# A change to a kernel

A Trainium2 kernel in raw Bass. Each change is traced through the code before it is run; then its result is given, and at the end why.

## The inputs

From the reference program:

~~~python
kernel_name = 'mk_perceiver_d2_seqx_r4_9baca3'
~~~

The reference program's inputs, by name, type and shape:

~~~text
x: float32 [1, 128, 256]
ctx_1024: float32 [1, 12544, 256]
mask_BxSxS2_bf1: bool [1, 128, 12544]
L0_xattn_Wq: float32 [256, 256]
L0_xattn_Wkv: float32 [256, 512]
L0_xattn_Wo: float32 [256, 256]
L0_attn_Wq: float32 [256, 768]
L0_attn_Wk: float32 [256, 768]
L0_attn_Wv: float32 [256, 1536]
L0_attn_Wg: float32 [256, 1536]
L0_attn_Wo: float32 [1536, 256]
L0_attn_conv_q: float32 [768, 4]
L0_attn_conv_k: float32 [768, 4]
L0_attn_conv_v: float32 [1536, 4]
L0_attn_Wgk: float32 [256, 12]
L0_attn_Wb: float32 [256, 12]
L0_attn_b_b: float32 [12]
L0_attn_A_log: float32 [12]
L0_attn_dt_bias: float32 [12]
L0_attn_g_norm_weight: float32 [128]
L0_ffn_router_w: float32 [8, 256]
L0_ffn_router_b: float32 [8]
L0_ffn_expert_w: float32 [8, 256, 256]
L0_ffn_expert_b: float32 [8, 256]
L1_xattn_Wq: float32 [256, 256]
L1_xattn_bq: float32 [256]
L1_xattn_Wk: float32 [256, 256]
L1_xattn_bk: float32 [256]
L1_xattn_Wv: float32 [256, 256]
L1_xattn_bv: float32 [256]
L1_attn_Wqkv: float32 [768, 256]
L1_attn_Wout: float32 [256, 256]
L1_attn_Wgate: float32 [256, 256]
L1_attn_bgate: float32 [256]
L1_attn_decay_param: float32 [16]
L1_ffn_Wg: float32 [256, 8]
L1_ffn_bg: float32 [8]
L1_ffn_We: float32 [8, 256, 256]
L1_ffn_be: float32 [8, 256]
~~~

## The kernel

This version passes the check below. Parts that the changes do not touch are left out, as marked.

~~~python
from contextlib import ExitStack
import concourse.bass as bass
from concourse import mybir
F32 = mybir.dt.float32
BF16 = mybir.dt.bfloat16
U8 = mybir.dt.uint8
ALU = mybir.AluOpType
ACT = mybir.ActivationFunctionType
AX = mybir.AxisListType
P = 128
D = 256
DC = D // P
M = 12544
CT = 7
CH = CT * P
HT = (4, 3)
HW = (HT[0] * P, HT[1] * P)
HO = (0, HW[0])
HCH = CH // 2
NCH = M // CH
# ... lines 21 to 23 left out
TWO_ONES = 1.0 + 127.0 / 65536.0
H0, D0 = 4, 64
S0 = D0 ** -0.5
H1, D1 = 16, 16
S1 = D1 ** -0.5
# ... lines 29 to 31 left out
NJ = len(K_TERM)
KROWS = NJ * D1
KONES = KROWS + 3
VW = H1 * (D1 + 1) + D1 - 1
NH, DK, DV = 12, 64, 128
KB = NH * DK // P
VB = NH * DV // P
CB = 2 * KB + VB
TAPS = 4
GH = 4
NG = NH // GH
# ... lines 43 to 46 left out
def build(nc, a, out):
# ... lines 48 to 50 left out
    def S(name):
        if name not in sems:
            sems[name] = nc.alloc_semaphore(name)
        return sems[name]
# ... lines 55 to 73 left out
    def sb(st, name, shape, dt=F32):
        return st.enter_context(nc.sbuf_tensor(name, shape, dt))
# ... lines 76 to 81 left out
    with ctx:
        psum = ctx.enter_context(nc.psum_tensor("bank", [P, 8, 512], F32))
        bank = [psum[:, i, :] for i in range(8)]
        bankb = [b.bitcast(BF16) for b in bank]
        keep = ctx.enter_context(ExitStack())
        xres = sb(keep, "xres", [P, D])
        ident = sb(keep, "ident", [P, P])
        identb = sb(keep, "identb", [P, P], BF16)
        onesb = sb(keep, "onesb", [P, P], BF16)
        tri = sb(keep, "tri", [P, P])
        below = sb(keep, "below", [P, P])
        mhalf = sb(keep, "mhalf", [P, NH])
        level = sb(keep, "level", [P, len(LEVELS) - 1, P])
        half = sb(keep, "half", [P, 2])
        stats = sb(keep, "stats", [P, 6])
        mv = sb(keep, "mv", [P, 2])
        rstd = sb(keep, "rstd", [P, 1])
        xn = sb(keep, "xn", [P, D])
        hT = sb(keep, "hT", [P, DC, P])
# ... lines 101 to 109 left out
            pool.wait_ge(S(tag + "_var"), 1)
            pool.tensor_scalar(rstd[:], mv[:, 1:2], LN_EPS, None, ALU.add).then_inc(S(tag + "_rstd"), 1)
            pool.wait_ge(S(tag + "_rstd"), nth(tag + "_rstd"))
            pool.tensor_tensor(rstd[:], rstd[:], mhalf[:, 0:1], ALU.pow).then_inc(S(tag + "_rstd"), 1)
            pool.wait_ge(S(tag + "_rstd"), nth(tag + "_rstd"))
        def ln_pe(pe, tag, b):
            pe.wait_ge(S(tag + "_xn"), 1)
            for k in range(DC):
                ins = pe.transpose(bank[b][:, k * P:(k + 1) * P], xn[:, k * P:(k + 1) * P], ident[:])
            ins.then_inc(S(tag + "_xnT"), 1)
        def spin(pe, b, n):
            for _ in range(n):
                pe.matmul(bank[b][:, 0:P], ident[:], ident[:], start=True, stop=True)
        def ln_act(act, tag, b):
            act.wait_ge(S(tag + "_xnT"), 1)
            act.copy(hT[:].rearrange("p k t -> p (k t)"), bank[b][:, 0:D]).then_inc(S(tag + "_hT"), 1)
        WTq = sb(keep, "WTq", [P, DC, D])
        b1 = sb(keep, "b1", [P, 2, DC])
        ew = sb(keep, "ew", [P, E * DC, D])
        rwmoe0 = sb(keep, "rwmoe0", [E, D])
        SQ = 32
        QC = D * SQ // P
        HG = HCH // SQ
        Wv01 = sb(keep, "Wv01", [P, DC, 2, D])
        ctxT0 = sb(keep, "ctxT0", [P, DC, CH])
        ctxA = sb(keep, "ctxA", [P, CH // SQ, QC])
        ctxL = ctxA[:].rearrange("p g c -> p (g c)").rearrange("p (i m) -> p i m", i=DC)
# ... lines 137 to 152 stand in the diff
            if part == 0:
                get(Wc[:, :, 0:KB * P], wcols(a["L0_attn_Wq"]))
                get(Wc[:, :, KB * P:2 * KB * P], wcols(a["L0_attn_Wk"]))
            elif part == 1:
                get(Wc[:, :, 2 * KB * P:], wcols(a["L0_attn_Wv"]))
            elif part == 2:
                get(Wg[:], wcols(a["L0_attn_Wg"]))
            elif part == 3:
                get(Wo[:], wcols(a["L0_attn_Wo"], NH))
            elif part == 4:
                get(Wgb[:, :, 0:NH], wcols(a["L0_attn_Wgk"]))
                get(Wgb[:, :, NH:], wcols(a["L0_attn_Wb"]))
            elif part == 5:
                get(convw[:, 0:KB], wcols(a["L0_attn_conv_q"], KB))
                get(convw[:, KB:2 * KB], wcols(a["L0_attn_conv_k"], KB))
                get(convw[:, 2 * KB:], wcols(a["L0_attn_conv_v"], VB))
            elif part == 6:
                get(gbias[:, 0:NH], a["L0_attn_dt_bias"].partition_broadcast(P))
                get(gbias[:, NH:], a["L0_attn_b_b"].partition_broadcast(P))
                get(nA[:], a["L0_attn_A_log"].partition_broadcast(P))
                get(gnw[:], a["L0_attn_g_norm_weight"].partition_broadcast(P))
        GW_LOADS = 14
        WEIGHT_PARTS = 7
        xa = ExitStack()
        Wo0 = sb(xa, "Wo0", [P, DC, D])
        run0 = sb(xa, "run0", [P, 2, H0])
# ... lines 179 to 203 left out
        v1s = vpair[:, 0:2 * CT * VW].rearrange("p (s t w) -> p s t w", s=2, t=CT)
        ctxM = vpair[:, CT * VW:CT * VW + DC * CH].rearrange("p (i m) -> p i m", i=DC)
        kf = sb(l0, "kf", [P, 2, HW[0]])
        kt3 = [sb(l0, f"kt3{half}", [P, 3, DC, HW[half]], BF16) for half in range(2)]
        raw1 = v0[:, 1].rearrange("p t h d -> p (t h d)")[:, 0:3 * DC * D].rearrange("p (w c d) -> p w c d", w=3, c=DC)
        kscr = [nc.dram_tensor(f"kscr{half}", (NCH, NJ, P, DC, HW[half]), BF16).ap() for half in range(2)]
# ... lines 210 to 213 left out
        NQ = P // SQ
# ... lines 215 to 230 left out
        def load_quarters(eng, tile, m, name):
            rows = m.rearrange("(i t) d -> t i d", t=SQ)
            for j in range(P // SQ):
                eng.dma_start(tile[j * SQ:(j + 1) * SQ], rows[:, :, j * QC:(j + 1) * QC]).then_inc(S(name), 16)
        def load_context(eng, c, s):
            for half in range(2):
                load_quarters(eng, ctx0[s][:, half * HG:(half + 1) * HG], ctx_rows[bass.ds(c * CH + half * HCH, HCH), :],
                              f"ctx0_{s}_{half}")
# ... lines 239 to 246 left out
        def turn_context(dve, k, c, s, n):
            half, i = k // 2, k % 2
            if i == 0:
                dve.wait_ge(S(f"ctx0_{s}_{half}"), 64 * n + 64)
# ... lines 251 to 258 left out
            groups = slice(half * HG, (half + 1) * HG)
# ... lines 260 to 263 left out
        def load_permuted(sp, tile, m, name):
            rows = input_rows(m)
            for j in range(P // SQ):
                sp.dma_start(tile[j * SQ:(j + 1) * SQ], rows[j]).then_inc(S(name), 16)
# ... lines 268 to 284 left out
        def value_ends(pool, s):
            v = v1s[:, s]
            pool.memset(v[:, :, 0:H1 * (D1 + 1)].rearrange("p t (h d) -> p t h d", h=H1)[:, :, :, D1],
                        1.0).then_inc(S("v1_ones"), 1)
            pool.memset(v[:, :, H1 * (D1 + 1):], 0.0).then_inc(S("v1_ones"), 1)
# ... lines 290 to 325 left out
        with nc.Block(no_gpsimd_drain=True) as block:
            @block.gpsimd
            def _(pool):
# ... lines 329 to 363 left out
                def parts(c, k):
                    half, b = k // 2, k % 2
                    kh, f = kt3[half], kf[:, k % 2, 0:HW[half]]
                    pool.wait_ge(S("kvread0"), kv_done(f"J{k}", c))
                    if b == 0:
                        if some(48 * c):
                            pool.wait_ge(S(f"kscr{half}"), 48 * c)
# ... lines 371 to 384 left out
            def _(sp):
# ... lines 386 to 393 left out
                def store_keys(c, half):
                    sp.wait_ge(S("k31"), 4 * c + 2 * half + 2)
                    for j, n in K_RUNS:
                        sp.dma_start(kscr[half][c, j:j + n].rearrange("k p b m -> p k (b m)"),
                                     kt3[half][:, 0:n].rearrange("p k b m -> p k (b m)")).then_inc(S(f"kscr{half}"), 16)
# ... lines 399 to 409 left out
                for b in range(DC):
                    sp.dma_start(b1[:, 1, b:b + 1],
                                 a["L1_xattn_bk"][b * P:(b + 1) * P].rearrange("(h d one) -> d h one", d=D1, one=1),
# ... lines 413 to 427 left out
                for half in range(2):
                    sp.wait_ge(S(f"kscr{half}"), 48 * NCH)
                    sp.wait_ge(S(f"vscr_{half}"), 16 * ((LATE + 1 - half) // 2))
            @block.tensor
            def _(pe):
# ... lines 433 to 437 left out
                def side(op, c, s, n):
# ... lines 439 to 456 left out
                    elif op[0] == "J":
# ... lines 458 to 463 left out
                        for i in range(DC):
                            ins = pe.matmul(bank[kv_bank(op, s)][:, 0:HW[half]], WTk[:, i, b * P:(b + 1) * P],
                                            turned_context(c)[:, i, HO[half]:HO[half] + HW[half]], start=(i == 0), stop=(i == DC - 1))
                        ins.then_inc(S("kv0"), 1)
                    elif op[0] == "S":
# ... lines 469 to 474 left out
                        r = slice(h % 2 * D0, (h % 2 + 1) * D0)
# ... lines 476 to 545 left out
            def _(dve):
                first_vector(dve)
                def side(op, c, s, n):
# ... lines 549 to 566 left out
                    elif op[0] == "W":
                        dve.wait_ge(S("raw1_in"), 144)
                        quarters = raw1.rearrange("p w c (i d) -> p w (c i) d", d=QC)
                        for i in range(DC):
                            for b in range(DC):
                                dve.transpose(WTk[:, i, b * P:(b + 1) * P].rearrange("p (d h) -> p h d", d=D1),
# ... lines 573 to 603 left out
                def turn_exps(c, s, op):
# ... lines 605 to 610 left out
                    rows = sc0[i * SQ:(i + 1) * SQ, s].rearrange("q h (t u m) -> q u h t m", t=CT, u=NQ)
                    dve.transpose(pT0[j * SQ:(j + 1) * SQ, :, :, i * SQ:(i + 1) * SQ].rearrange("m t h q -> m h t q"),
                                  rows[:, j]).then_inc(S("turn0"), 1)
# ... lines 614 to 641 left out
            def _(act):
                first_scalar(act)
                def side(op, c, s, n):
# ... lines 645 to 655 left out
                    elif op[0] == "J":
# ... lines 657 to 662 left out
                        act.activation(kf[:, k % 2, 0:HW[half]], bank[kv_bank(op, s)][:, 0:HW[half]], ACT.Identity,
                                       bias=b1[:, 1, b:b + 1]).then_inc(S("kvread0"), 1)
                    elif op[0] == "V":
# ... lines 666 to 678 left out
                        act.copy(v1s[:, s, k, 0:H1 * (D1 + 1)].rearrange("p (h d) -> p h d", h=H1)[:, :, 0:D1],
                                 bank[kv_bank(op, s)][:, D:2 * D].rearrange("p (h d) -> p h d", h=H1)
# ... lines 681 to 686 left out
                def exps(c, s, half, h):
                    cols = slice(half * HCH, (half + 1) * HCH)
                    act.wait_ge(S("neg0"), c + 1)
                    act.activation(sc0[:, s, h, cols], sc0[:, s, h, cols], ACT.Exp, bias=neg0[:, h:h + 1],
# ... lines 691 to 721 left out
        xpad = sb(gd, "xpad", [P, 2 * KB, P + TAPS - 1])
        cv = sb(gd, "cv", [P, CB, P])
        vp = vpair[:].rearrange("p (k s b t) -> p k s b t", k=TAPS, s=2, b=GH)
# ... lines 725 to 735 left out
        sg = sb(gd, "sg", [P, NH, DV])
# ... lines 737 to 745 left out
        Y = sb(gd, "Y", [P, NH, P // 2])
        Z = sb(gd, "Z", [P, NH, P])
        vt = sb(gd, "vt", [P, NH, DV])
        w = sq
        at = sb(gd, "at", [P, NH, P])
        oh = R
        oT = Ek
        GROUPS = ((KB, 4), (KB + 4, 2), (0, 4), (4, 2), (2 * KB, 4), (2 * KB + 4, 4), (2 * KB + 8, 4))
        GBANK = (0, 1, 2, 3, 6, 5, 6)
        PARTS = (0, 0, 2, 3, 5, 7, 9)
        DB, ZB, XB, SIDE = (4, 5, 6), (7, 0, 1), (4, 2, 3), (5, 6, 5)
        KP = (0, 0, 3)
        EBANK = (5, 6, 5, 6, 4, 2, 3, 4)
        EFREED = {2: 1, 3: 2, 7: 5}
        NL = len(LEVELS) - 2
        HALF = P // 2
        def hb(g):
            return slice(g * GH, (g + 1) * GH)
        def b4(i):
            return bank[i][:].rearrange("p (h t) -> p h t", h=GH)
        def b4c(i):
            return bank[i][:, 0:GH * HALF].rearrange("p (h t) -> p h t", h=GH)
        def rows(half):
            return slice(half * HALF, (half + 1) * HALF)
        def two(i, g):
            return psum[:, i:i + 2, g % 2 * D:(g % 2 + 1) * D].rearrange("p e (j t) -> p e j t", t=P)
        MIDBANK = ((5, 0), (4, 0), (4, D), (5, 0), (7, 0), (7, D), (6, 0))
# ... lines 773 to 779 stand in the diff
                sp.dma_start(ew[:], a["L0_ffn_expert_w"].rearrange("e (c p) d -> p (e c) d", p=P)).then_inc(S("ew0_in"), 16)
                sp.dma_start(rwmoe0[:], a["L0_ffn_router_w"]).then_inc(S("moe0rw_in"), 16)
                sp.wait_ge(S("v1mid"), CT)
# ... lines 783 to 788 stand in the diff
                dve.wait_ge(S("o0step"), nth("o0step"))
                dve.tensor_tensor(rd0[:], acc0[:, :, D0], fl0[:], ALU.mult).then_inc(S("o0step"), 1)
                dve.wait_ge(S("o0step"), nth("o0step"))
                dve.reciprocal(rd0[:], rd0[:]).then_inc(S("o0step"), 1)
                dve.wait_ge(S("o0step"), nth("o0step"))
                dve.tensor_tensor(rd0[:], rd0[:], fl0[:], ALU.mult).then_inc(S("o0step"), 1)
                dve.wait_ge(S("o0step"), nth("o0step"))
                o3 = o0[:].rearrange("p (h d) -> p h d", h=H0)
                dve.tensor_tensor(o3, acc0[:, :, 0:D0], bc(rd0[:], 2, [P, H0, D0]), ALU.mult).then_inc(S("o0"), 1)
                dve.wait_ge(S("o0"), nth("o0"))
                dve.wait_ge(S("x1_psum"), 1)
                dve.tensor_tensor(xres[:], xres[:], bank[6][:, 0:D], ALU.add).then_inc(S("x1"), 1)
                dve.wait_ge(S("x1"), nth("x1"))
                ln_dve(dve, "ln1")
                dve.wait_ge(S("gates_psum"), 1)
                dve.tensor_tensor(gz[:], bank[7][:, 0:2 * NH], gbias[:], ALU.add).then_inc(S("gstep"), 1)
                dve.wait_ge(S("gstep"), nth("gstep"))
                dve.tensor_scalar(gp[:], gz[:, 0:NH], -1.0, None, ALU.mult).then_inc(S("gstep"), 1)
                dve.wait_ge(S("gstep"), nth("gstep"))
                dve.tensor_tensor(ge[:, 0:NH], gz[:, 0:NH], gp[:], ALU.min).then_inc(S("gstep"), 1)
                dve.wait_ge(S("gstep"), nth("gstep"))
                dve.tensor_scalar(ge[:, NH:], gz[:, NH:], -1.0, None, ALU.mult).then_inc(S("ge_in"), 1)
                dve.wait_ge(S("ge_in"), nth("ge_in"))
                dve.tensor_scalar(gp[:], gz[:, 0:NH], 0.0, None, ALU.max).then_inc(S("gstep"), 1)
                dve.wait_ge(S("gstep"), nth("gstep"))
                dve.wait_ge(S("ge"), 1)
                dve.tensor_scalar(ge[:], ge[:], 1.0, None, ALU.add).then_inc(S("ge1"), 1)
# ... lines 816 to 825 left out
                for g in range(2):
                    b0, n = GROUPS[g]
                    dve.wait_ge(S("tap"), g + 1)
                    for j in range(TAPS - 1):
# ... lines 830 to 833 left out
                        if j == TAPS - 2:
# ... lines 835 to 846 left out
                for g in range(NG):
# ... lines 848 to 852 left out
                    for half in range(2):
                        r = rows(half)
                        dve.tensor_tensor(U[r, hb(g)], AT[r, hb(g), r], bc(levelc[r, 0], 1, [HALF, GH, HALF]), ALU.mult
                                          ).then_inc(S("Ustep"), 1)
                    dve.wait_ge(S("Ustep"), 2 * g + 2)
                    dve.tensor_tensor(U[:, hb(g)], U[:, hb(g)], bc(levelc[:, NL + 1], 1, [P, GH, HALF]), ALU.add).then_inc(S("U1"), 1)
                    dve.wait_ge(S("U1"), g + 1)
                    dve.transpose(X[:, hb(g)], U[:, hb(g)]).then_inc(S("X1"), 1)
                def values_rows(g):
                    dve.wait_ge(S("vT"), g + 1)
                    dve.tensor_tensor(vt[:, hb(g)], b4(SIDE[g]), bc(rk[:, hb(g)], 2, [P, GH, P]), ALU.mult).then_inc(S("vt"), 1)
# ... lines 864 to 866 left out
                for n in range(1, NL + 1):
                    for g in range(NG):
                        if n > 1:
                            dve.wait_ge(S("X"), NG * (n - 2) + g + 1)
                            dve.transpose(U[:, hb(g)], X[:, hb(g)]).then_inc(S("U"), 1)
                        dve.wait_ge(S("Zmm"), NG * (n - 1) + g + 1)
                        dve.tensor_tensor(Y[:, hb(g)], b4c(ZB[g]), bc(levelc[:, n], 1, [P, GH, HALF]), ALU.mult).then_inc(S("Z"), 1)
                    if n == 4:
                        dve.wait_ge(S("n2q"), 1)
                        dve.tensor_scalar(tq[:], bank[SIDE[0]][:, 0:NH], 1e-6, DV * LN_EPS * DK, ALU.add, ALU.mult).then_inc(S("tq"), 1)
                    if n == NL:
                        query_rows(2)
                    for g in range(NG):
                        dve.wait_ge(S("XZ"), NG * (n - 1) + g + 1)
# ... lines 881 to 884 left out
                        else:
                            dve.wait_ge(S("U"), NG * (NL - 2) + g + 1)
# ... lines 887 to 891 left out
                for g in range(NG):
                    values_rows(g)
                for g in range(NG):
# ... lines 895 to 899 left out
                def normalised(g):
                    dve.wait_ge(S("og"), g + 1)
                    dve.wait_ge(S("rms"), g + 1)
                    dve.tensor_tensor(oh[:, hb(g)], oh[:, hb(g)], bc(ss[:, hb(g)], 2, [P, GH, DV]), ALU.mult).then_inc(S("on"), 1)
                for g in range(NG):
# ... lines 905 to 908 left out
                    dve.tensor_tensor(oh[:, hb(g)], b4(XB[g]), sg[:, hb(g)], ALU.mult).then_inc(S("og"), 1)
                    if g:
                        normalised(g - 1)
                normalised(NG - 1)
                dve.wait_ge(S("x2_psum"), 1)
                dve.tensor_tensor(xres[:], xres[:], bank[SIDE[0]][:, 0:D], ALU.add).then_inc(S("x2"), 1)
                dve.wait_ge(S("x2"), nth("x2"))
            @block.scalar
            def _(act):
                def tap(g):
                    b0, n = GROUPS[g]
                    act.wait_ge(S("cproj"), g + 1)
                    act.copy(xpad[:, b0:b0 + n, TAPS - 1:], b4(GBANK[g])[:, 0:n])
                    for j in range(n):
                        ins = act.activation(cv[:, b0 + j], bank[GBANK[g]][:, j * P:(j + 1) * P], ACT.Copy,
                                             scale=convw[:, b0 + j, TAPS - 1:TAPS])
                    ins.then_inc(S("tap"), 1)
                def keep_rows(g):
                    b0, n = GROUPS[g]
                    act.wait_ge(S("cproj"), g + 1)
                    act.copy(xpad[:, b0:b0 + n, TAPS - 1:], b4(GBANK[g])[:, 0:n]).then_inc(S("qcopy"), 1)
                def products(g, part):
                    b0, n = GROUPS[g]
                    if part == 0:
                        act.wait_ge(S("cproj"), g + 1)
                        if g >= 4:
                            act.wait_ge(S("convp"), g - 3)
                    for j in range(2 * part, 2 * part + 2):
                        for k in range(TAPS):
                            late, w_ = TAPS - 1 - k, convw[:, b0 + j, k:k + 1]
# ... lines 939 to 944 left out
                def gate(g):
                    act.wait_ge(S("gproj"), g + 1)
                    act.activation(sg[:, hb(g)], b4(SIDE[g]), ACT.Silu).then_inc(S("sg"), 1)
# ... lines 948 to 951 left out
                def take_mid(t, n):
                    b, o = MIDBANK[t]
                    act.wait_ge(S("v1mid_psum"), t + n)
                    act.copy(v1s[:, 0, t:t + n, 0:H1 * (D1 + 1)].rearrange("p t (h d) -> p t h d", h=H1)[:, :, :, 0:D1],
                             bank[b][:, o:o + n * D].rearrange("p (t h d) -> p t h d", t=n, h=H1)).then_inc(S("v1mid"), n)
# ... lines 957 to 978 left out
                for g in range(NG):
# ... lines 980 to 982 left out
                for g in range(NG):
                    act.wait_ge(S("Ek"), g + 1)
                    for h in range(g * GH, (g + 1) * GH):
# ... lines 986 to 989 left out
                act.wait_ge(S("vp_zero"), TAPS - 1)
# ... lines 991 to 995 left out
                for n in range(1, NL):
# ... lines 997 to 1000 left out
                    if n == 2:
                        silu(2, "convp", 1)
                        silu(3, "convp", 2)
# ... lines 1004 to 1007 left out
                    if n == 3:
                        silu(4, "convp", 3)
                        silu(5, "convp", 4)
                    if n == 4:
                        silu(6, "convp", 5)
                for g in range(NG):
                    act.wait_ge(S("wmm"), g + 1)
                    act.copy(w[:, hb(g)], b4(XB[g])).then_inc(S("w"), 1)
                for g in range(NG):
                    act.wait_ge(S("zmm"), g + 1)
                    act.copy(Z[HALF:, hb(g)], b4(ZB[g])[HALF:]).then_inc(S("z"), 1)
                for g in range(NG):
                    act.wait_ge(S("omm"), g + 1)
                    act.activation(Z[:, hb(g)], b4(XB[g]), ACT.Square).then_inc(S("osq"), 1)
                def expert(i):
                    act.wait_ge(S("e0T_psum"), i + 1)
                    act.copy(eT0[:, :, i, :], bank[EBANK[i]][:].rearrange("p (k o) -> p k o", k=DC)).then_inc(S("e0T"), 1)
                for i in range(4):
                    expert(i)
                for g in range(NG):
                    act.wait_ge(S("oT_psum"), g + 1)
                    act.copy(oT[:, hb(g)], b4(ZB[g])).then_inc(S("oT"), 1)
# ... lines 1030 to 1033 left out
            def _(pe):
                def heads(g, b, lhs, rhs, name, transpose=False):
                    for j in range(GH):
                        h = g * GH + j
# ... lines 1038 to 1041 left out
                def blocks(g, b, lhs, rhs, name, width):
                    for j in range(GH):
                        for half in range(2):
                            r, h = rows(half), g * GH + j
# ... lines 1046 to 1055 left out
                def gate(g):
                    for k in range(DC):
                        ins = pe.matmul(bank[SIDE[g]][:], hT[:, k, :], Wg[:, k, g * 512:(g + 1) * 512],
# ... lines 1059 to 1064 left out
                def against_keys(g, b, other, name):
                    for h in range(g * GH, (g + 1) * GH):
                        e, o = h % 2, g % 2 * D + h % GH // 2 * P
# ... lines 1068 to 1070 left out
                def into_rows(g):
                    pe.wait_ge(S("oT"), g + 1)
                    for h in range(g * GH, (g + 1) * GH):
                        ins = pe.matmul(bank[SIDE[0]][:, 0:D], oT[:, h], Wo[:, h], start=(h == 0), stop=(h == NH - 1))
                    if g == NG - 1:
                        ins.then_inc(S("x2_psum"), 1)
# ... lines 1077 to 1111 left out
                for g in range(NG):
# ... lines 1113 to 1116 left out
                    pe.matmul(b4(DB[g]), ident[:], bc(hidden[:], 1, [P, GH, P]), start=True, stop=False)
# ... lines 1118 to 1124 left out
                for g in range(NG):
# ... lines 1126 to 1131 left out
                for n in range(1, NL + 1):
                    for g in range(NG):
                        if n == 1:
                            if g == 1:
                                pe.wait_ge(S("sg"), 1)
                                gate(2)
                            if g == 2:
                                pe.wait_ge(S("sg"), 2)
                                project(4)
                            pe.wait_ge(S("X1"), g + 1)
                        else:
                            pe.wait_ge(S("X"), NG * (n - 2) + g + 1)
# ... lines 1144 to 1151 left out
                    for g in range(NG):
                        pe.wait_ge(S("Z"), NG * (n - 1) + g + 1)
                        if n > 1:
                            pe.wait_ge(S("U"), NG * (n - 2) + g + 1)
# ... lines 1156 to 1159 left out
                    if n == 1:
                        pe.wait_ge(S("sg"), 3)
# ... lines 1162 to 1170 left out
                for g in range(NG):
# ... lines 1172 to 1176 left out
                    heads(g, SIDE[g], lambda h: cv[:, 2 * KB + h], None, "vT", True)
                for g in range(NG):
# ... lines 1179 to 1181 left out
                for g in range(NG):
                    pe.wait_ge(S("w"), g + 1)
                    for j in range(GH):
                        h = g * GH + j
# ... lines 1186 to 1188 left out
                for g in range(NG):
                    pe.wait_ge(S("z"), g + 1)
                    for j in range(GH):
                        h = g * GH + j
# ... lines 1193 to 1195 left out
                for g in range(NG):
                    pe.wait_ge(S("dl"), g + 1)
                    heads(g, XB[g], lambda h: at[:, h], lambda h: w[:, h], "omm")
                def expert(i):
                    if i in (2, 3):
                        pe.wait_ge(S("e0T"), EFREED[i])
                    if EBANK[i] in XB and i < 7:
                        pe.wait_ge(S("og"), XB.index(EBANK[i]) + 1)
# ... lines 1204 to 1207 left out
                    ins.then_inc(S("e0T_psum"), 1)
                pe.wait_ge(S("ew0_in"), 16)
                for i in range(4):
                    expert(i)
                for g in range(NG):
                    pe.wait_ge(S("on"), g + 1)
                    heads(g, ZB[g], lambda h: oh[:, h], None, "oT_psum", True)
# ... lines 1215 to 1219 left out
                into_rows(NG - 1)
            @block.gpsimd
            def _(pool):
                pool.memset(xpad[:, :, 0:TAPS - 1], 0.0).then_inc(S("xpad_zero"), 1)
                pool.tensor_scalar(hidden[:], tri[:], -1.0, 1e4, ALU.add, ALU.mult).then_inc(S("hidden"), 1)
                pool.wait_ge(S("hidden"), 1)
                for half in range(2):
                    r = rows(half)
# ... lines 1228 to 1232 left out
                pool.wait_ge(S("vscr_mid"), 16)
                for j in range(TAPS - 1):
                    pool.memset(vp[:, j, :, :, 0:TAPS - 1 - j].rearrange("p s b t -> p (s b) t"), 0.0).then_inc(S("vp_zero"), 1)
                def add_taps(g):
                    b0, n = GROUPS[g]
                    c, t = cv[:, b0:b0 + n], [vp[:, k, g % 2, 0:n] for k in range(TAPS)]
# ... lines 1239 to 1243 left out
                    pool.tensor_tensor(c, c, t[0], ALU.add).then_inc(S("convp"), 1)
                pool.wait_ge(S("U1"), NG)
# ... lines 1246 to 1252 left out
                pool.tensor_scalar(gnw[:], gnw[:], float(DV) ** 0.5, None, ALU.mult).then_inc(S("gnw"), 1)
                pool.wait_ge(S("gnw"), 1)
                pool.wait_ge(S("sg"), NG)
                pool.tensor_tensor(sg[:], sg[:], bc(gnw[:], 1, [P, NH, DV]), ALU.mult).then_inc(S("sgw"), 1)
                for g in range(NG):
                    pool.wait_ge(S("ss"), 2 * g + 2)
                    pool.tensor_tensor(ss[:, hb(g)], ss[:, hb(g)], mhalf[:, hb(g)], ALU.pow).then_inc(S("rms"), 1)
                spent.extend(name for name in sems if name not in STILL)
# ... lines 1261 to 1263 left out
        gw.close()
        def experts(tag, router, router_rows, router_bias, expert_bias, top, last, loads=None, clears=None, turned=None, x=xres, turn_last=None, rw=None):
# ... lines 1266 to 1316 left out
            def mixture_tensor(pe):
# ... lines 1318 to 1340 left out
                if turn_last:
                    pe.wait_ge(S("e0T"), E)
# ... lines 1343 to 1416 left out
                        dve.tensor_tensor(xres[:], xres[:], bank[2][:, 0:D], ALU.add).then_inc(S(n("step")), 1)
                        dve.wait_ge(S(n("step")), nth(n("step")))
                    dve.wait_ge(S(n("y")), e // 2 + 1 + e // (E - 1))
                    dve.scalar_tensor_tensor(out=xres[:], in0=y_psum(e),
                                                 scalar=wr[:, e:e + 1], in1=xres[:], op0=ALU.mult, op1=ALU.add
                                                 ).then_inc(S(n("step" if e < E - 1 else "x")), 1)
                    if e < E - 1:
                        dve.wait_ge(S(n("step")), nth(n("step")))
                dve.wait_ge(S(n("x")), 1)
            return mo, mixture_sync, mixture_gpsimd, mixture_tensor, mixture_scalar, mixture_vector
        lw = ExitStack()
        lraw = sb(lw, "lraw", [P, 10, D])
        QAT = DC * 10 * P
        OAT = QAT + H1 * P
        lT = home[:, 0:QAT].rearrange("p (k b o) -> p k b o", k=DC, b=10)
        qrows = home[0:KONES, QAT:OAT].bitcast(BF16).rearrange("r (s h q) -> r s h q", s=2, h=H1)
        ots1 = home[:, OAT:OAT + GH * P]
        o1 = home[:, OAT + GH * P:OAT + GH * P + D]
        blk16 = home[:, OAT + GH * P + D:OAT + GH * P + D + P]
        qf = home[:, OAT + GH * P + D + P:OAT + GH * P + 2 * D + P].rearrange("p (b q) -> p b q", b=DC)
        q3 = home[:, OAT + GH * P + 2 * D + P:OAT + GH * P + 2 * D + P + 3 * DC * P // 2].bitcast(BF16).rearrange(
            "p (t b q) -> p t b q", t=3, b=DC)
        dec = sb(lw, "dec", [P, DC])
        bg = sb(lw, "bg", [P, DC])
        xb = ExitStack()
        acc1 = sb(xb, "acc1", [P, H1, D1 + 1])
# ... lines 1443 to 1450 stand in the diff
        dm1 = sb(l1, "dm1", [P, 2, H1])
        f1 = sb(l1, "f1", [P, 2, H1])
        HP = 32
        neg1 = sb(l1, "neg1", [P, H1])
        n31 = sb(l1, "n31", [P, 3, HP], BF16)
        n3T1 = sb(l1, "n3T1", [3 * HP, 2, P], BF16)
        p1 = sb(l1, "p1", [P, PR, GH * P])
# ... lines 1458 to 1470 stand in the diff
                             vscr[c, :, tiles].rearrange("p t w -> p (t w)")).then_inc(S(f"v1_{c % R1}"), 16)
        def l1_loads(sp):
            o = (0, 6, 8, 10)
            for k, name in enumerate(("L1_attn_Wqkv", "L1_attn_Wout", "L1_attn_Wgate")):
                sp.dma_start(lraw[:, o[k]:o[k + 1]], wcols(a[name], o[k + 1] - o[k])).then_inc(S("lraw_in"), 16)
            dp = a["L1_attn_decay_param"].rearrange("(c h) -> c h", c=DC)
            for c in range(DC):
                sp.dma_start(dec[:, c:c + 1], dp[c].unsqueeze(1).to_broadcast([HL // DC, DL]).unsqueeze(2)
                             ).then_inc(S("dec_in"), 16)
# ... lines 1480 to 1487 stand in the diff
            pool.memset(acc1[:], 0.0).then_inc(S("acc1"), 1)
            pool.memset(run1[:], LOWEST).then_inc(S("run1_lowest"), 1)
            value_ones(pool, 1)
        def value_ones(pool, r):
            pool.memset(v1[:, r, :, 0:H1 * (D1 + 1)].rearrange("p t (h d) -> p t h d", h=H1)[:, :, :, D1],
                        1.0).then_inc(S("v1late_ones"), 1)
            pool.memset(v1[:, r, :, H1 * (D1 + 1):], 0.0).then_inc(S("v1late_ones"), 1)
        release(spent)
        v1late = v1[:, 1:3].rearrange("p r t w -> p (r t) w")
        LATES = (LATE, NCH - 1)
        LU = 2 * CT
        LBANK = (4, 5, 7)
        LAFTER = (4, 5, 7, 8, 10, 11, 13, 14, 16, 17, 18, 20)
        LATE_FIRST = 2 + sum(1 for n in LAFTER if n <= H1 + 2)
        NPICK = 4
        PBANK = (4, 5, 6, 7)
        def turn_last_tensor(pe):
            for i in (6, 7):
                for k in range(DC):
                    for c in range(DC):
                        ins = pe.transpose(bank[EBANK[i]][:, (k * DC + c) * P:(k * DC + c + 1) * P],
                                           ew[:, i * DC + c, k * P:(k + 1) * P], ident[:])
                ins.then_inc(S("e0T_psum"), 1)
        def turn_last_scalar(act):
            for i in (6, 7):
                act.wait_ge(S("e0T_psum"), i + 1)
                act.copy(eT0[:, :, i, :], bank[EBANK[i]][:].rearrange("p (k o) -> p k o", k=DC)).then_inc(S("e0T"), 1)
# ... lines 1515 to 1517 left out
        SM1, ST1, OT1 = (0, 2), (4, 5, 6), 7
        LB = (6, 7, 0, 1, 2)
        UNITS = CT * H1 // GH
# ... lines 1521 to 1551 left out
        PRO1 = tuple(("S", 0, h) for h in range(H1)) + (("S", 1, 0), ("S", 1, 1), ("S", 1, 2), ("M", 0, 0)) + tuple(("S", 1, h) for h in range(3, SPLIT))
# ... lines 1553 to 1556 left out
        def krow(h):
            return h % (P // D1) * DC + h // (P // D1)
        def second_sync(sp):
            def rows(c):
                sp.wait_ge(S("n3T1"), c + 1)
                for k in range(3):
                    sp.dma_start(qrows[KROWS + k:KROWS + k + 1, c % 2],
                                 n3T1[k * HP:k * HP + H1, c % 2, :]).then_inc(S(f"mrow1_{c % 2}"), 16)
            def late_weights(sp, part):
                if part == 0:
                    sp.dma_start(ew[:], a["L1_ffn_We"].rearrange("e (c p) d -> p (e c) d", p=P)).then_inc(S("moe1ew_in"), 16)
            gather(sp, 1, 0)
            gather(sp, 1, 1)
            sp.wait_ge(S("qpicked"), NPICK)
            sp.dma_start(qrows[0:KROWS, 1], qrows[0:KROWS, 0]).then_inc(S("qrows_copy"), 16)
# ... lines 1572 to 1576 left out
            rows(0)
            gather(sp, 2, 0)
            gather(sp, 2, 1)
# ... lines 1580 to 1583 left out
            for c in range(NCH):
                if R1 <= c + 2 < NCH:
                    sp.wait_ge(S("st1"), UNITS * c)
                    gather(sp, c + 2, 1)
                    sp.wait_ge(S("pv1"), UNITS * c)
                    fetch_values(sp, c + 2)
                if c + 1 < NCH:
                    rows(c + 1)
                if c + 3 < NCH:
                    sp.wait_ge(S("st1"), UNITS * c + HT[0] * 4)
                    gather(sp, c + 3, 0)
                else:
                    late_weights(sp, c + 3 - NCH)
        def make_picks(pool):
# ... lines 1598 to 1600 left out
            for j in range(NJ):
                pool.tensor_copy(picks[:, :, Q_TERM[j], j * D1:(j + 1) * D1],
                                 identb[:].rearrange("p (l d) -> p l d", d=D1)).then_inc(S("picks"), 1)
        def second_gpsimd(pool):
            def maximum(c):
# ... lines 1606 to 1609 left out
                    pool.wait_ge(S("mt1"), c)
                pool.tensor_scalar(n31[:, 0, 0:H1], run1[:, s], -1.0, None, ALU.mult).then_inc(S("maxstep1"), 1)
                pool.wait_ge(S("maxstep1"), 4 * c + 2)
                pool.tensor_tensor(neg1[:], neg1[:], n31[:, 0, 0:H1], ALU.subtract).then_inc(S("maxstep1"), 1)
                pool.wait_ge(S("maxstep1"), 4 * c + 3)
                pool.tensor_copy(n31[:, 1, 0:H1], neg1[:]).then_inc(S("maxstep1"), 1)
                pool.wait_ge(S("maxstep1"), 4 * c + 4)
                pool.tensor_tensor(n31[:, 2, 0:H1], neg1[:], n31[:, 1, 0:H1], ALU.subtract).then_inc(S("n31"), 1)
                if some(c - 1):
                    pool.wait_ge(S("f1"), c - 1)
                pool.tensor_tensor(dm1[:, s], run1[:, 1 - s], run1[:, s], ALU.subtract).then_inc(S("dm1"), 1)
            def rescale(c):
                pool.wait_ge(S("acc1"), 2 * c + 1)
                pool.wait_ge(S("f1"), c + 1)
                pool.tensor_tensor(acc1[:], acc1[:], bc(f1[:, c % 2, :], 2, [P, H1, D1 + 1]), ALU.mult).then_inc(S("acc1"), 1)
            def block_mask():
                pool.memset(blk16[:], 1.0).then_inc(S("blk16"), 1)
                pool.wait_ge(S("blk16"), nth("blk16"))
                v = blk16[:].rearrange("p (b u) -> p b u", u=DL)
                pool.affine_select(out=v, in_=v, compare_op=ALU.is_ge, fill=0.0, base=0,
                                              pattern=[[-DL, P // DL], [0, DL]], channel_multiplier=1).then_inc(S("blk16"), 1)
                pool.wait_ge(S("blk16"), nth("blk16"))
                pool.affine_select(out=v, in_=v, compare_op=ALU.is_ge, fill=0.0, base=DL - 1,
                                              pattern=[[DL, P // DL], [0, DL]], channel_multiplier=-1).then_inc(S("blk16"), 1)
            make_picks(pool)
            ln_pool(pool, "ln2")
            pool.wait_ge(S("qpick_psum"), NPICK)
# ... lines 1637 to 1656 stand in the diff
            def sm_free(op):
                i = SMPOS[op] - 2
                if i >= 0:
                    kind, c, h = SMSEQ[i]
                    if kind == "S":
                        pe.wait_ge(S("smread1"), H1 * c + h + 1)
                    elif kind == "M":
                        pe.wait_ge(S("n3T1"), c + 1)
                    else:
                        pe.wait_ge(S("acc1"), 2 * c + 3)
            def score(c, h):
                r, b = c % R1, sm_bank(("S", c, h))
                if h == 0:
                    for half in range(2):
                        pe.wait_ge(S(f"krows{half}_{r}"), 16 * GPARTS * (c // R1 + 1))
# ... lines 1672 to 1678 stand in the diff
                sm_free(("M", c, 0))
                pe.transpose(bankb[sm_bank(("M", c, 0))][0:3 * HP, 0:P], n31[:].rearrange("p k h -> p (k h)"),
                             identb[:]).then_inc(S("mt1"), 1)
            def turn(c):
                pe.wait_ge(S("ots1"), c + 1)
                sm_free(("R", c, 0))
                b = sm_bank(("R", c, 0))
                for j in range(4):
                    ins = pe.transpose(bank[b][:, j * P:(j + 1) * P], ots1[:, j * P:(j + 1) * P], ident[:])
                ins.then_inc(S("ob1"), 1)
            def side(kind, c, h):
                if kind == "S":
                    score(c, h)
                elif kind == "M":
                    turn_maximum(c)
                else:
                    turn(c)
            def scores(c, u):
                t, j, g = u // 4, u % 4, UNITS * c + u
                if u == 0:
                    if c == 0:
                        pe.wait_ge(S("krows_ones"), 2)
                    if c == 1:
                        pe.wait_ge(S("krows_ones"), 4)
                        pe.wait_ge(S("qrows_copy"), 16)
                    pe.wait_ge(S(f"mrow1_{c % 2}"), 48 * (c // 2 + 1))
                if some(g - 2):
                    pe.wait_ge(S("exp1"), g - 2)
                half = t // HT[0]
# ... lines 1708 to 1714 stand in the diff
                t, j, g = u // 4, u % 4, UNITS * c + u
                pe.wait_ge(S("exp1"), g + 1)
                if u == 0:
                    if some(c):
                        pe.wait_ge(S("ots1"), c)
                    pe.wait_ge(S(f"v1_{c % R1}"), 32 * (c // R1 + 1))
                for i in range(GH):
                    h = GH * j + i
                    ins = pe.matmul(bank[OT1][32 * i:32 * i + 32, j * P:(j + 1) * P],
                                    v1[:, c % R1, t, h * (D1 + 1):h * (D1 + 1) + 32],
                                    p1[:, g % PR, i * P:(i + 1) * P],
                                    start=(u == 0), stop=(t == CT - 1), skip_group_check=True)
                ins.then_inc(S("pv1"), 1)
            spin(pe, 3, 10)
            ln_pe(pe, "ln2", 4)
            spin(pe, 3, 2)
            pe.wait_ge(S("ln2_hT"), 1)
            for b in range(DC):
                for i in range(DC):
                    ins = pe.matmul(bank[5][:, b * P:(b + 1) * P], WTq[:, i, b * P:(b + 1) * P],
                                    hT[:, i, :], start=(i == 0), stop=(i == DC - 1))
            ins.then_inc(S("q1_psum"), 1)
            pe.wait_ge(S("lraw_in"), 48)
            for i, b in enumerate(LB):
                for k in range(DC):
                    for c in range(2):
                        ins = pe.transpose(bank[b][:, (k * 2 + c) * P:(k * 2 + c + 1) * P],
# ... lines 1742 to 1754 left out
            def pick_rows(i):
                pe.wait_ge(S("lT"), (0, 0, 1, 2)[i])
                for l in range(2):
                    for k in range(3):
                        ins = pe.matmul(bank[PBANK[i]][0:KROWS, l * D:(l + 1) * D], picks[:, 2 * i + l, k, :],
# ... lines 1760 to 1797 left out
        def second_vector(dve):
# ... lines 1799 to 1812 left out
            def largest(c, h):
                b = sm_bank(("S", c, h))
                dve.wait_ge(S("sm1"), H1 * c + h + 1)
# ... lines 1816 to 1823 left out
            def running(c):
                s = c % 2
                dve.wait_ge(S("smread1"), H1 * (c + 1))
# ... lines 1827 to 1829 left out
            def add_values(c):
                dve.wait_ge(S("acc1"), 2 * c + 2)
                dve.wait_ge(S("ob1"), c + 1)
                dve.tensor_tensor(acc1[:], acc1[:],
                                  bank[sm_bank(("R", c, 0))].rearrange("p (h d) -> p h d", h=H1)[:, :, 0:D1 + 1],
                                  ALU.add).then_inc(S("acc1"), 1)
            def side(kind, c, h):
                if kind == "S":
                    largest(c, h)
                    if h == H1 - 1:
# ... lines 1840 to 1858 left out
        def second_scalar(act):
# ... lines 1860 to 1864 left out
            def softmax(c, u):
                g = UNITS * c + u
                act.wait_ge(S("st1"), g + 1)
                if some(g - PR + 1):
                    act.wait_ge(S("pv1"), g - PR + 1)
                act.activation(p1[:, g % PR, :], bank[ST1[g % 3]][:], ACT.Exp).then_inc(S("exp1"), 1)
# ... lines 1871 to 1875 left out
            for i in range(NPICK):
                act.wait_ge(S("qpick_psum"), i + 1)
                act.copy(qrows[0:KROWS, 0].rearrange("r (b l) q -> r l b q", b=DC)[:, 2 * i:2 * i + 2],
                         bank[PBANK[i]][0:KROWS].rearrange("r (l b q) -> r l b q", l=2, b=DC)).then_inc(S("qpicked"), 1)
            def take_late(i):
# ... lines 1881 to 1883 left out
                act.copy(v1late[:, i, 0:H1 * (D1 + 1)].rearrange("p (h d) -> p h d", h=H1)[:, :, 0:D1],
                         bank[LBANK[i % 3]][:, 0:D].rearrange("p (h d) -> p h d", h=H1)).then_inc(S("v1late"), 1)
# ... lines 1886 to 1907 left out
        l1.close()
# ... lines 1909 to 1925 left out
        def linear_vector(dve):
            dve.wait_ge(S("acc1"), 2 * NCH + 1)
            dve.reciprocal(rd1[:], acc1[:, :, D1]).then_inc(S("lstep"), 1)
            dve.wait_ge(S("lstep"), nth("lstep"))
            o3 = o1[:].rearrange("p (h d) -> p h d", h=H1)
            dve.tensor_tensor(o3, acc1[:, :, 0:D1], bc(rd1[:], 2, [P, H1, D1]), ALU.mult).then_inc(S("lstep"), 1)
# ... lines 1932 to 2003 left out
        def linear_tensor(pe):
# ... lines 2005 to 2018 left out
            for i, part in ((3, 1), (4, 0), (5, 2)):
                for c in range(DC):
                    for k in range(DC):
                        ins = pe.matmul(bank[i][:, c * P:(c + 1) * P], lT[:, k, DC * part + c, :], hT[:, k, :],
# ... lines 2023 to 2059 left out
        with nc.Block(no_gpsimd_drain=True) as block:
            @block.sync
            def _(sp):
# ... lines 2063 to 2067 left out
            def _(pool):
# ... lines 2069 to 2073 left out
            def _(pe):
# ... lines 2075 to 2079 left out
            def _(act):
# ... lines 2081 to 2085 left out
            def _(dve):
# ... lines 2087 to 2111 left out
~~~

## The check

Each version is built for the chip and then run in the instruction-level simulator with its race detector on. The run must end, and the outputs must be finite and agree with the reference within bounds. A version can fail by a data race, a semaphore race, a deadlock, NaN or inf, wrong values, a read of memory that it has not written, or a refusal by the build. The simulator fills memory that was never written with NaN and refuses most reads of bytes that still belong to an earlier tile.

## Change 1, to the kernel above

~~~diff
--- before.py
+++ after.py
@@ -137,16 +137,16 @@
         LATE = NCH - 3
         home = sb(keep, "home", [P, DC * CB * P])
         eT0 = home[:, 0:DC * E * D].rearrange("p (k e d) -> p k e d", k=DC, e=E)
+        Wg = sb(keep, "Wg", [P, DC, NH * DV])
+        vpair = sb(keep, "vpair", [P, TAPS * 2 * GH * P])
         gw = ExitStack()
         Wc = home[:].rearrange("p (k o) -> p k o", k=DC)
-        Wg = sb(gw, "Wg", [P, DC, NH * DV])
         Wo = sb(gw, "Wo", [P, NH, D])
         Wgb = sb(gw, "Wgb", [P, DC, 2 * NH])
         convw = sb(gw, "convw", [P, CB, TAPS])
         gbias = sb(gw, "gbias", [P, 2 * NH])
         nA = sb(gw, "nA", [P, NH])
         gnw = sb(gw, "gnw", [P, DV])
-        vpair = sb(gw, "vpair", [P, TAPS * 2 * GH * P])
         def load_later_weights(eng, part):
             def get(dst, src):
                 eng.dma_start(dst, src).then_inc(S("gw_in"), 16)
@@ -773,7 +773,16 @@
         def even_odd(tile, g):
             return tile[:, hb(g)].rearrange("p (j e) t -> p e j t", e=2)
         spent = []
-        STILL = ("rms", "og", "on", "oT_psum", "oT", "ew0_in", "e0T_psum", "e0T", "x2_psum", "x2", "vscr_mid", "moe0rw_in")
+        STILL = ("rms", "og", "on", "oT_psum", "oT", "ew0_in", "e0T_psum", "e0T", "x2_psum", "x2", "vscr_mid", "moe0rw_in", "sg", "convp", "krows0_0", "krows1_0")
+        R1, GPARTS = 3, 4
+        krows = [[vpair[0:KONES].bitcast(BF16).rearrange("r (h m) -> r h m", h=H1)],
+                 [Wg[0:KONES].rearrange("r c n -> r (c n)").bitcast(BF16).rearrange("r (h m) -> r h m", h=H1)]]
+        def gather(sp, c, half):
+            for part in range(GPARTS):
+                heads = slice(part * H1 // GPARTS, (part + 1) * H1 // GPARTS)
+                sp.dma_start(krows[half][c % R1][0:KROWS, heads].rearrange("r h m -> r (h m)"),
+                             kscr[half][c].rearrange("j (d h) b m -> (j d) (h b) m", d=D1)[:, heads].rearrange("r h m -> r (h m)")
+                             ).then_inc(S(f"krows{half}_{c % R1}"), 16)
         with nc.Block(no_gpsimd_drain=True) as block:
             @block.sync
             def _(sp):
@@ -783,6 +792,10 @@
                 sp.dma_start(vscr[NCH - 2].rearrange("p t w -> p (t w)"),
                              v1s[:, 0].rearrange("p t w -> p (t w)")).then_inc(S("vscr_mid"), 16)
                 sp.wait_ge(S("vscr_mid"), 16)
+                sp.wait_ge(S("sg"), NG)
+                gather(sp, 0, 1)
+                sp.wait_ge(S("convp"), 5)
+                gather(sp, 0, 0)
             @block.vector
             def _(dve):
                 dve.tensor_scalar(fl0[:], run0[:, 1], -MASKED / 2, None, ALU.is_gt).then_inc(S("o0step"), 1)
@@ -1443,8 +1456,10 @@
         bv1 = sb(xb, "bv1", [P, D])
         rd1 = sb(xb, "rd1", [P, H1])
         l1 = ExitStack()
-        R1, PR = 3, 8
-        krows = [sb(l1, f"krows{half}", [KONES, R1, H1, HW[half]], BF16) for half in range(2)]
+        PR = 8
+        krest = [sb(l1, f"krest{half}", [KONES, R1 - 1, H1, HW[half]], BF16) for half in range(2)]
+        for half in range(2):
+            krows[half].extend(krest[half][:, r] for r in range(R1 - 1))
         v1 = sb(l1, "v1", [P, R1, CT, VW])
         mx1 = sb(l1, "mx1", [P, 2, H1])
         run1 = sb(l1, "run1", [P, 2, H1])
@@ -1458,13 +1473,6 @@
         HB = P // D1
         pickhome = v1[:, 2].rearrange("p t w -> p (t w)")[:, 0:3 * HB * KROWS // 2]
         picks = pickhome.bitcast(BF16).rearrange("p (l k r) -> p l k r", l=HB, k=3)
-        GPARTS = 4
-        def gather(sp, c, half):
-            for part in range(GPARTS):
-                heads = slice(part * H1 // GPARTS, (part + 1) * H1 // GPARTS)
-                sp.dma_start(krows[half][0:KROWS, c % R1, heads].rearrange("r h m -> r (h m)"),
-                             kscr[half][c].rearrange("j (d h) b m -> (j d) (h b) m", d=D1)[:, heads].rearrange("r h m -> r (h m)")
-                             ).then_inc(S(f"krows{half}_{c % R1}"), 16)
         def fetch_values(sp, c):
             for tiles in (slice(0, HT[0]), slice(HT[0], CT)):
                 sp.dma_start(v1[:, c % R1, tiles].rearrange("p t w -> p (t w)"),
@@ -1480,8 +1488,6 @@
             sp.dma_start(bg[:], a["L1_attn_bgate"].rearrange("(c p) -> p c", c=DC),
                          allow_slow_non_contiguous=True).then_inc(S("bg_in"), 16)
             sp.dma_start(bv1[:], a["L1_xattn_bv"].partition_broadcast(P)).then_inc(S("bv1_in"), 16)
-            gather(sp, 0, 0)
-            gather(sp, 0, 1)
             fetch_values(sp, 0)
         def l1_clears(pool):
             pool.memset(n31[:], 0.0).then_inc(S("n31_zero"), 1)
@@ -1637,20 +1643,19 @@
             value_ones(pool, 2)
             pool.wait_ge(S("v1late_ones"), 4)
             pool.wait_ge(S("q3"), 3)
-            def ones_rows(half, slots):
-                pool.memset(krows[half][KROWS:KONES, slots].rearrange("p s h m -> p (s h m)").bitcast(F32),
-                            TWO_ONES).then_inc(S("krows_ones"), 1)
+            def ones_rows(rows):
+                pool.memset(rows.bitcast(F32), TWO_ONES).then_inc(S("krows_ones"), 1)
                 pool.wait_ge(S("krows_ones"), nth("krows_ones"))
-            ones_rows(0, slice(0, 1))
-            ones_rows(1, slice(0, 1))
-            ones_rows(0, slice(1, R1))
+            for half in range(2):
+                ones_rows(krows[half][0][KROWS:KONES].rearrange("p h m -> p (h m)"))
+            ones_rows(krest[0][KROWS:KONES].rearrange("p s h m -> p (s h m)"))
             for c in range(NCH):
                 maximum(c)
                 if c:
                     rescale(c - 1)
                 else:
                     pool.wait_ge(S("dm1"), 1)
-                    ones_rows(1, slice(1, R1))
+                    ones_rows(krest[1][KROWS:KONES].rearrange("p s h m -> p (s h m)"))
                     block_mask()
             rescale(NCH - 1)
         def second_tensor(pe):
@@ -1672,7 +1677,7 @@
                 sm_free(("S", c, h))
                 for half in range(2):
                     ins = pe.matmul(bank[b + half][:, 0:HW[half]], qrows[0:KROWS, 0, h, :],
-                                    krows[half][0:KROWS, r, krow(h), :], start=True, stop=True)
+                                    krows[half][r][0:KROWS, krow(h), :], start=True, stop=True)
                 ins.then_inc(S("sm1"), 1)
             def turn_maximum(c):
                 pe.wait_ge(S("n31"), c + 1)
@@ -1708,7 +1713,7 @@
                 cols = slice((t - half * HT[0]) * P, (t - half * HT[0] + 1) * P)
                 for i in range(GH):
                     h = GH * j + i
-                    ins = pe.matmul(bank[ST1[g % 3]][:, i * P:(i + 1) * P], krows[half][:, c % R1, krow(h), cols],
+                    ins = pe.matmul(bank[ST1[g % 3]][:, i * P:(i + 1) * P], krows[half][c % R1][:, krow(h), cols],
                                     qrows[:, c % 2, h, :], start=True, stop=True)
                 ins.then_inc(S("st1"), 1)
             def values(c, u):
~~~

### Trace

1. Hunks in order.
- `Wg` (`[P, DC, NH*DV]`) and `vpair` (`[P, TAPS*2*GH*P]`) move from `gw` to `keep`.
- `STILL` gains `sg`, `convp`, `krows0_0`, `krows1_0`. `R1`, `GPARTS` and `gather` move up. `krows[0][0]` becomes a view of `vpair`, and `krows[1][0]` a view of `Wg`.
- The sync program of the second block adds `wait sg >= NG`, `gather(sp, 0, 1)`, `wait convp >= 5`, `gather(sp, 0, 0)`.
- `krest[half]` has two slots, and a build-level `for half in range(2)` appends them to `krows[half]`.
- The old `gather` and its two calls in `l1_loads` go.
- `ones_rows` takes a row view. `score` and `scores` index `krows[half][slot]`.

2. Do the views have the right size? `vpair` has 4\*2\*4\*128 = 4096 fp32 per partition, so 8192 bf16 = 16 heads x 512, and `HW[0]` is 512. `Wg` has 2\*12\*128 = 3072 fp32, so 6144 bf16 = 16 x 384, and `HW[1]` is 384. Both are whole contiguous rows, so the flattening and splitting are regular. Each remaining slot is `[KONES, H1, HW[half]]`, the same shape as the views. The list has length 3: `c % R1` = 0 gives the view, 1 gives `krest[:, 0]`, 2 gives `krest[:, 1]`. For c = 3 the slot is 0 again, c = 13 (the last, `NCH` = 12544/896 = 14) gives slot 1. No index leaves the list.

3. Space. While `gw` is open the same two tiles exist as before. While `l1` is open, `keep` is larger by 12288 + 16384 = 28672 bytes per partition, and `krest` is smaller by 16\*512\*2 + 16\*384\*2 = 28672 bytes. The sum is unchanged. After `l1.close()` the 28672 bytes stay occupied, but the two `krest` tiles (57344 bytes) and `p1` and `v1` have gone; the later allocations are not all printed, so that total cannot be formed.

4. Is `Wg` still read when `gather(sp, 0, 1)` overwrites it? The readers are `gate(g)` on PE, `Wg[:, k, g*512:(g+1)*512]`. ACT does `act.wait_ge(S("gproj"), g + 1)`, then the Silu with `.then_inc(S("sg"), 1)`. There are NG = 3 groups, so `sg` reaches 3 only after the third gate projection was read. PE itself waits `sg` 3 later. The pool multiplication of `sg` counts on `sgw`, so it does not inflate the count. `sp.wait_ge(S("sg"), NG)` closes it. The `gproj` increment line itself is left out, but ACT's read of the product depends on it.

5. Is `vpair` free when `gather(sp, 0, 0)` starts? Its earlier uses as `v1s` and `ctxM` end at column 4018 and 3801. The last visible reader of `v1s[:, 0]` is the store counted on `vscr_mid`, and sync waits for 16. `ctxM` feeds the PE products that `take_mid` consumes, and sync waited `v1mid` = CT = 7 first. Then it holds `vp`: zeroed by pool, written by ACT's `products`, read by pool's `add_taps`, whose last instruction adds `t[0]` and increments `convp`.

6. Is 5 the last value of `convp`? `silu(2, "convp", 1)`, `silu(3, ..., 2)`, up to `silu(6, "convp", 5)` give five groups, 2 to 6. `products(g)` for g = 6 waits `convp` >= 3, for g = 5 >= 2, so both slots of group parity are covered. At 5, group 6 has been read, and that pool add read `t[0]` that ACT wrote. The inner adds at 1239 to 1243 are left out. They stand ahead of the final add on Pool, and its `convp` increment, on a compute instruction, covers Pool's earlier adds too. The DVE taps for groups 0 and 1 are partly left out; nothing printed there names `vp`.

7. The DRAM source. `gather` reads `kscr[half][0]`. `store_keys` increments `kscr{half}` by 16 for each run, and the first block's sync program ends with `wait_ge(S(f"kscr{half}"), 48 * NCH)`. The Trainium skill says in its DMA page that a full completion increment means the data landed and that the same queue does not order a DMA that reads what an earlier DMA wrote. Here a wait for all 14 chunks stands before the read, so the source is complete.

8. Can the destination be hit while the gathers fly across the block boundary? The tiles are in `keep`, so no `l1`, `lw` or `xb` allocation covers them. This is the purpose of the move: with them still in `gw`, `gw.close()` would hand the bytes on. The pool memset of `krows[half][0][KROWS:KONES]` names other partitions than `0:KROWS`, so it needs no order with the DMA. PE's `score` waits `krows{half}_{r}` at 16\*4\*(c//3 + 1): 64 for c = 0, met by four parts of one gather. For c = 3 it is 128. The removed calls in `l1_loads` took the same four increments, so the count stays exact.

9. Reuse of slot 0 for c = 3: `gather(sp, c + 3, 0)` at c = 0 waits `st1` >= 16, with `HT[0] * 4` = 16 units, after which all half-0 reads by `scores` are done. Half 1 for c = 3 comes at loop c = 1, after `st1` >= UNITS = 28. These lines did not change, and the view is the same slot.

10. The clears. `spent.extend(name for name in sems if name not in STILL)` runs when pool's program is traced, after the sync program, so `krows0_0` and `krows1_0` exist in `sems` by then. Without the new names they would be cleared or released with DMA increments pending. `sg` and `convp` have a waiter on sync that pool does not follow; they too are in `STILL`. `v1mid` remains in `spent`, but sync passes that wait before it issues the store that pool awaits on `vscr_mid`. The clearing lines are left out (1261 to 1263). Keeping `sg` and `convp` costs two more held semaphores; the number in use cannot be formed.

11. `krows_ones`. Counts are: half 0 slot 0 -> 1, half 1 slot 0 -> 2, `krest[0]` -> 3, `krest[1]` -> 4. PE waits 2 at c = 0 and 4 at c = 1. These match the slots read: c = 0 reads slot 0 of both, c = 1 reads slot 1 of both. The memset views are fp32 over an even number of bf16 elements, 8192 or 6144 and twice that, and pool writes SBUF only. The start partition is `KROWS`, as it was.

12. Deadlock? Sync in the second block waits for `sg` and `convp` only after issuing `ew` and `rwmoe0`. PE's `ew0_in` wait is already served, and no engine there waits on a gather. The new waits are met by ACT and pool, which do not depend on sync afterwards.

13. The name `half`. Build scope has `half = sb(keep, "half", [P, 2])`. The old line used a comprehension, which keeps its variable to itself; the new `for half in range(2):` statement rebinds the tensor's name to 1. Would a later function read `half[...]`? Every printed use after it is a local loop variable, a parameter or an assignment such as `half = t // HT[0]`. The functions defined and called before, the first two blocks, were already built with the tensor. The expert mixture and linear lines are partly left out, so a late use of the tensor cannot be excluded; it would end the build with a type error. The tile stands beside `level`, whose `levelc` form serves the second block, which hints at an early use only.

14. Weighing. No race, count or size fault appears in the printed lines. The riskiest new access is the gather into `vpair` during the second block, closed by `sp.wait_ge(S("convp"), 5)`, with `sp.wait_ge(S("sg"), NG)` doing the same for `Wg`. The remaining doubts are the rebound `half` and the semaphore total, both resting on unseen lines. The forecast is a pass.

Verdict before the run: it passes the check (chance of passing: 77 in 100).

### Result

The version passed the check. It also gave the right result on a Trainium2 chip.

## Why change 1 passed

A near version failed with a semaphore race:

~~~text
SemaphoreRace: Pool (I-4755) clears semaphore 165:sg from 3 to 0 and is not ordered after SP (I-3637)'s wait for it >= 3, which this update can make false again: on hardware the wait may pass before that, after it, or never.
~~~

From that version to this one:

~~~diff
--- before.py
+++ after.py
@@ -774,5 +774,5 @@
             return tile[:, hb(g)].rearrange("p (j e) t -> p e j t", e=2)
         spent = []
-        STILL = ("rms", "og", "on", "oT_psum", "oT", "ew0_in", "e0T_psum", "e0T", "x2_psum", "x2", "vscr_mid", "moe0rw_in", "krows0_0", "krows1_0")
+        STILL = ("rms", "og", "on", "oT_psum", "oT", "ew0_in", "e0T_psum", "e0T", "x2_psum", "x2", "vscr_mid", "moe0rw_in", "sg", "convp", "krows0_0", "krows1_0")
         R1, GPARTS = 3, 4
         krows = [[vpair[0:KONES].bitcast(BF16).rearrange("r (h m) -> r h m", h=H1)],
~~~

The change lets the sync queue load chunk 0's keys into `Wg` and `vpair` while the second block still runs. Data safety rests on `sp.wait_ge(S("sg"), NG)` before `gather(sp, 0, 1)` and `sp.wait_ge(S("convp"), 5)` before `gather(sp, 0, 0)`: three Silu groups have drained the gate products, and the five added tap groups have been read.

Those waits create a second duty. Pool collects `spent` from every semaphore not in `STILL`, and the near run shows that it clears them. SP is now a late waiter on `sg`, and no printed line orders Pool after that wait. Without `"sg"` in `STILL`, Pool (I-4755) cleared `sg` from 3 to 0 unordered after SP (I-3637)'s wait for 3. Pool's own `pool.wait_ge(S("sg"), NG)` shows that the count arrived, not that SP had looked at it.

The one line that differs adds `"sg"` and `"convp"` to `STILL`, so they leave `spent`. `convp` has the same shape of wait; the message names only `sg`, so a race on `convp` alone is likely but not run. The rule comes from the message: a clear must be ordered after every wait it could make false again. The names `krows0_0` and `krows1_0` stand in both versions, so this pair does not test them.

The trace in hindsight. The forecast was right. Step 10 decided it: it saw that `sg` and `convp` "have a waiter on sync that pool does not follow", which is the pair the message names for `sg`. Steps 4 to 6 closed the data side. Its column ends in step 5 recount: with `VW` = 16\*17 + 15 = 287, `v1s` ends at 2\*7\*287 = 4018, and `ctxM` ends at 7\*287 + 2\*896 = 2009 + 1792 = 3801. Steps 3, 6, 10 and 13 leaned on left-out lines; the pass settles the space, the semaphore total and the rebound `half`.

To carry over. When a change adds a wait on an existing semaphore from another engine, check that whatever later clears or releases that semaphore is ordered after the new wait, or that the name is kept out of the clear.
